# A change to a kernel

A Trainium2 kernel in Tile. Each change is traced through the code before it is run; then its result is given, and at the end why.

## The inputs

From the reference program:

~~~python
kernel_name = 'mk_decoder_preln_d2_seqx_r4_004f61'
~~~

The reference program's inputs, by name, type and shape:

~~~text
x: float32 [32, 100, 256]
ctx_768: float32 [32, 361, 192]
mask_BxS2_bk0: bool [32, 361]
mask_1x1xSxS2_bk0: bool [1, 1, 100, 361]
L0_attn_w_qkv: float32 [256, 768]
L0_attn_w_proj: float32 [256, 256]
L0_xattn_ln_x_g: float32 [192]
L0_xattn_ln_x_b: float32 [192]
L0_xattn_ln_l_g: float32 [256]
L0_xattn_ln_l_b: float32 [256]
L0_xattn_qn_g: float32 [64]
L0_xattn_kn_g: float32 [64]
L0_xattn_Wq: float32 [256, 256]
L0_xattn_Wkv: float32 [512, 192]
L0_xattn_Wlkv: float32 [512, 256]
L0_xattn_Wo: float32 [256, 256]
L0_xattn_bo: float32 [256]
L0_ffn_in_proj_w: float32 [768, 256]
L0_ffn_in_proj_b: float32 [768]
L0_ffn_out_proj_w: float32 [256, 256]
L0_ffn_out_proj_b: float32 [256]
L0_ffn_gate_w: float32 [8, 256]
L0_ffn_gate_b: float32 [8]
L0_ffn_expert_w: float32 [8, 256, 256]
L0_ffn_expert_b: float32 [8, 256]
L0_ffn_ln1_w: float32 [256]
L0_ffn_ln1_b: float32 [256]
L0_ffn_ln2_w: float32 [256]
L0_ffn_ln2_b: float32 [256]
L1_attn_wq: float32 [256, 256]
L1_attn_bq: float32 [256]
L1_attn_wk: float32 [256, 256]
L1_attn_bk: float32 [256]
L1_attn_wv: float32 [256, 256]
L1_attn_bv: float32 [256]
L1_attn_wo: float32 [256, 256]
L1_attn_bo: float32 [256]
L1_attn_w1: float32 [16, 256]
L1_attn_b1: float32 [256]
L1_attn_w2: float32 [256, 16]
L1_attn_b2: float32 [16]
L1_attn_hadamard: float32 [8, 8]
L1_attn_rot: float32 [16, 8, 3]
L1_xattn_ln_gamma: float32 [256]
L1_xattn_ln_beta: float32 [256]
L1_xattn_Wq: float32 [256, 1024]
L1_xattn_Wkv: float32 [192, 2048]
L1_xattn_Wo: float32 [1024, 256]
L1_xattn_bo: float32 [256]
L1_ffn_shared_w1: float32 [1024, 256]
L1_ffn_shared_w2: float32 [256, 1024]
L1_ffn_experts_w1: float32 [8, 1024, 256]
L1_ffn_experts_w2: float32 [8, 256, 1024]
L1_ffn_gate_w: float32 [8, 256]
~~~

## The kernel

This version passes the check below. Parts that the changes do not touch are left out, as marked.

~~~python
from contextlib import ExitStack
import numpy as np
import concourse.bass as bass
import concourse.tile as tile
from concourse import mybir
from concourse.masks import make_identity
from concourse._compat import with_exitstack
F32 = mybir.dt.float32
U8 = mybir.dt.uint8
U32 = mybir.dt.uint32
I32 = mybir.dt.int32
AF = mybir.ActivationFunctionType
ALU = mybir.AluOpType
AX = mybir.AxisListType
P = 128
B, T, D = 32, 100, 256
S2, DC = 361, 192
G = 4
NG = B // G
GT = G * T
H = 16
XH = 4
E = 8
HID = 1024
NTOK = B * T
NCH = NTOK // 128
# ... lines 27 to 31 left out
CCH = [(0, 128), (128, 128), (256, 105)]
# ... lines 33 to 37 left out
COLS = [
    ("x0_xg", 2), ("x0_xb", 2), ("x0_lg", 2), ("x0_lb", 2), ("x0_qg", 1), ("x0_kg", 1),
# ... lines 40 to 43 left out
    at, out = 0, {}
# ... lines 45 to 49 left out
COL_AT, N_COLS = places(COLS)
@with_exitstack
def kernel_body(ctx: ExitStack, tc: tile.TileContext, io: dict, out: bass.AP):
    nc = tc.nc
    const = ctx.enter_context(tc.tile_pool(name="const", bufs=1))
    small = ctx.enter_context(tc.tile_pool(name="small", bufs=3))
    dram = ctx.enter_context(tc.tile_pool(name="dram", bufs=1, space=bass.MemoryType.DRAM))
    psum = {}
    def share_psum(**bufs):
        for name in list(psum)[::-1]:
            psum.pop(name)[0].__exit__(None, None, None)
        for name, n in bufs.items():
            cm = tc.tile_pool(name=name, bufs=n, space=bass.MemoryType.PSUM)
            psum[name] = cm, cm.__enter__()
    share_psum(sc=2, mm=3, po=1)
    def sc_tile():
        return psum["sc"][1].tile([P, 2, 512], F32, tag="sc", name="sc")
    def mm_tile():
        return psum["mm"][1].tile([P, 512], F32, tag="mm", name="mm")
    def po_tile():
        return psum["po"][1].tile([P, 512], F32, tag="po", name="po")
    ident = const.tile([P, P], F32, name="ident")
    make_identity(nc, ident)
    neghalf = const.tile([P, G], F32, name="neghalf")
    nc.gpsimd.memset(neghalf, -0.5)
    half = const.tile([P, 8], F32, name="half")
    nc.gpsimd.memset(half, 0.5)
# ... lines 77 to 83 left out
    def row(name, n=T):
        a, b = ROW_AT[name]
        return rows[:n, a:b]
    def col(name, i=0, n=P):
        a, _ = COL_AT[name]
        return cols[:n, a + i : a + i + 1]
    def bc(ap, axis, n):
        ap = ap.unsqueeze(axis)
        shape = list(ap.shape)
        shape[axis] = n
        return ap.to_broadcast(shape)
    turn = [0]
    def evac(dst, src):
# ... lines 97 to 99 left out
        else:
            nc.scalar.copy(dst, src)
    def evac_affine(dst, src, scale=None, bias=None):
        turn[0] += 1
        if turn[0] % 2 == 0:
            nc.scalar.activation(
                dst, src, AF.Identity, bias=0.0 if bias is None else bias,
                scale=1.0 if scale is None else scale,
            )
        elif scale is None:
            nc.vector.tensor_scalar(dst, src, bias, None, ALU.add)
        elif bias is None:
            nc.vector.tensor_scalar(dst, src, scale, None, ALU.mult)
        else:
            nc.vector.tensor_scalar(dst, src, scale, bias, ALU.mult, ALU.add)
    def stats(src, n, np_=T, twice=False, tag=""):
        st = small.tile([P, G, 6], F32, tag="st", name="st")
        mv = norms.tile([P, G, 2], F32, tag="mv" + tag, name="mv")
        va = small.tile([P, G], F32, tag="va", name="va")
# ... lines 119 to 139 left out
    def transposed(dst, src, gain=None, bias=None, tiles=None):
        if tiles is None:
            ps = sc_tile()
            ps = [ps[:, 0, :], ps[:, 1, :]]
        else:
            ps = [tiles() for _ in range(2)]
        for c in range(2):
            for i in range(G):
                nc.tensor.transpose(
                    ps[c][:, i * T : (i + 1) * T], src[:, i, c * P : (c + 1) * P], ident[:T, :T]
                )
        for c in range(2):
            if gain is None:
                evac(dst[:, c, :], ps[c][:, :GT])
            else:
                evac_affine(dst[:, c, :], ps[c][:, :GT], col(gain, c), col(bias, c))
# ... lines 156 to 159 left out
    def in_order(more=mybir.EngineType.Pool):
# ... lines 161 to 166 left out
    def load_x(g):
        nc.sync.dma_start(xs[g], io["x"][g * G : (g + 1) * G].rearrange("b t d -> t b d"))
# ... lines 169 to 174 left out
    def close_weights(n):
        wt_open.pop(n).__exit__(None, None, None)
    def weight(pool, name, k, n, p=P):
        t = pool.tile([p, k // p, n], F32, tag=name, name=name)
        nc.sync.dma_start(t, io[name].rearrange("(c p) n -> p c n", p=p))
        return t
    def plain(pool, name, shape):
        t = pool.tile(shape, F32, tag=name, name=name)
        nc.sync.dma_start(t, io[name])
# ... lines 184 to 186 left out
    nc.scalar.dma_start(causal, io["causal"])
    a0_w = weight(w0, "a0_w", D, 768)
    nc.scalar.dma_start(cols, io["cols"])
    nc.scalar.dma_start(rows, io["rows"].to_broadcast([P, N_ROWS]))
# ... lines 191 to 193 left out
    def heads_attention(pool, w, wo, bias, norm, turn, res, fill):
        qTs, kTs, vas, sms, exs, eTs, backs, oTs, turned_ = {}, {}, {}, {}, {}, {}, {}, {}, {}
        def queries_or_keys(g, m):
            if m == 0:
                qTs[g] = pool.tile([P, 2, 2, GT], F32, tag="qT", name="qT")
                kTs[g] = pool.tile([P, 2, GT], F32, tag="kT", name="kT")
# ... lines 200 to 205 left out
            if m < 2:
                for e, keep in enumerate((col("even"), col("odd"))):
                    dst = qTs[g][:, e, c, :]
                    if e == 0:
                        nc.scalar.activation(
                            dst, ps[:, :GT], AF.Identity, scale=keep,
                            bias=0.0 if bias is None else qbias[:, c : c + 1],
                        )
                    elif bias is None:
                        nc.vector.tensor_scalar(dst, ps[:, :GT], keep, None, ALU.mult)
                    else:
                        nc.vector.tensor_scalar(
                            dst, ps[:, :GT], col(bias[0], c), keep, ALU.add, ALU.mult
                        )
            elif bias is None:
                nc.scalar.copy(kTs[g][:, c, :], ps[:, :GT])
            else:
                nc.scalar.activation(
                    kTs[g][:, c, :], ps[:, :GT], AF.Identity, bias=col(bias[1], c)
                )
        if bias is not None:
            qbias = pool.tile([P, 2], F32, name="qbias", bufs=1)
            for c in range(2):
                nc.vector.tensor_tensor(
                    qbias[:, c : c + 1], col(bias[0], c), col("even"), ALU.mult
                )
        def values(s):
# ... lines 233 to 243 left out
            if bias is None:
                nc.scalar.copy(v3[:, :, 0:16], p3)
            else:
                nc.vector.tensor_tensor(
                    v3[:, :, 0:16], p3, row(bias[2]).rearrange("p (h d) -> p h d", d=16), ALU.add
                )
            vas[s] = va
        def scores(s):
            g, i = s // G, s % G
            tok = slice(i * T, (i + 1) * T)
            both = [sc_tile() for _ in range(2)]
            for j in range(4):
                for r in range(4):
                    p0, c, e = 32 * r, j // 2, j % 2
                    nc.tensor.matmul(
                        both[r // 2][:T, r % 2, j * T : (j + 1) * T],
                        qTs[g][p0 : p0 + 32, e, c, tok], kTs[g][p0 : p0 + 32, c, tok],
                        start=True, stop=True,
                    )
            return both
        def masked(s, hf, ps):
            sm = pool.tile([T, 8, T], F32, tag="s", name="s", bufs=3)
            nc.vector.tensor_tensor(
                sm.rearrange("p (r j) k -> p r j k", r=2),
                ps[:T, :, :GT].rearrange("p r (j k) -> p r j k", k=T),
                bc(bc(causal, 1, 4), 1, 2), ALU.add,
            )
            sms[s, hf] = sm
        def lowered(s, hf):
            sm = sms[s, hf]
            nmx = small.tile([T, 8], F32, tag="nmx", name="nmx")
            nc.vector.tensor_reduce(nmx, sm, AX.X, ALU.max, negate=True)
            nc.gpsimd.tensor_tensor(sm, sm, bc(nmx, 2, T), ALU.add)
        def exponentials(s, hf):
            ex = pool.tile([T, 8, T], F32, tag="ex", name="ex", bufs=4)
            nc.scalar.activation(ex, sms.pop((s, hf)), AF.Exp, scale=0.25)
            exs[s, hf] = ex
        def turn_weights(s):
            for r in range(4):
                pt = mm_tile()
                for j in range(4):
                    nc.tensor.transpose(
                        pt[:T, j * T : (j + 1) * T], exs[s, r // 2][:, 4 * (r % 2) + j, :],
                        ident[:T, :T],
# ... lines 288 to 290 left out
                if r == 2:
                    nc.vector.tensor_copy(dst, pt[:T, :GT])
                else:
                    nc.scalar.copy(dst, pt[:T, :GT])
                eTs[s, r] = eT
            exs.pop((s, 0)), exs.pop((s, 1))
        def sums(s):
            po = po_tile()
            for r in range(4):
                for j in range(4):
                    h0 = (8 * (j // 2) + 2 * r + j % 2) * 17
                    nc.tensor.matmul(
                        po[32 * j : 32 * j + 32, r * T : (r + 1) * T], vas[s][:, h0 : h0 + 32],
                        eTs[s, r][:, j, :], start=True, stop=True, tile_position=(0, 32 * j),
                    )
            back = pool.tile([P, GT], F32, tag="back", name="back")
            nc.scalar.copy(back, po[:, :GT])
            backs[s] = back
            vas.pop(s)
        def divided(s):
            pt = mm_tile()
            for r in range(4):
                nc.tensor.transpose(
                    pt[:T, r * P : (r + 1) * P], backs[s][:, r * T : (r + 1) * T], ident
                )
            p3 = pt[:T, :].rearrange("p (h d) -> p h d", d=32)
            rc = small.tile([T, H], F32, tag="rc", name="rc")
            nc.vector.reciprocal(rc, p3[:, :, 16])
            o = pool.tile([T, H, 16], F32, tag="o", name="o")
            nc.vector.tensor_tensor(o, p3[:, :, 0:16], bc(rc, 2, 16), ALU.mult)
            backs[s] = o
        def turn_sums(s):
            pt = mm_tile()
            for c in range(2):
                nc.tensor.transpose(
                    pt[:, c * T : (c + 1) * T],
                    backs[s][:, 8 * c : 8 * c + 8, :].rearrange("p h d -> p (h d)"),
                    ident[:T, :T],
                )
            oT = pool.tile([P, 2, T], F32, tag="oT", name="oT")
            nc.scalar.copy(oT.rearrange("p c t -> p (c t)"), pt[:, : 2 * T])
            oTs[s] = oT
            backs.pop(s)
        def output(s):
            oT = oTs.pop(s)
# ... lines 336 to 338 left out
        with in_order():
# ... lines 340 to 345 left out
            ps = scores(0)
            for hf in range(2):
                masked(0, hf, ps[hf])
                lowered(0, hf)
                exponentials(0, hf)
            for part in range(3):
                norm(1, part)
            for s in range(B + 1 + fill.steps):
                g, i = s // G + 1, s % G
                more = s + 1 < B
                if more:
                    ps = scores(s + 1)
# ... lines 358 to 368 left out
                if 1 <= s <= B:
                    divided(s - 1)
                if more:
                    masked(s + 1, 1, ps[1])
                if s < B:
                    turn_weights(s)
                fill(s, 1)
                if more:
                    lowered(s + 1, 1)
                    values(s + 1)
                if 1 <= s <= B:
                    turn_sums(s - 1)
                if more:
                    exponentials(s + 1, 0)
                if s < B:
                    sums(s)
                fill(s, 2)
                if 1 <= s <= B:
                    output(s - 1)
                if more:
                    exponentials(s + 1, 1)
                if i == 3 and g + 1 < NG:
                    norm(g + 1, 2)
                fill(s, 3)
# ... lines 393 to 401 stand in the diff
        xns = {}
        def norm(g, part):
            if part == 0:
                xns[g] = stats(xs[g], G, tag="n")
            elif part == 1:
                xn = pool.tile([T, G, D], F32, tag="xn", name="xn")
                centered(xn, xs[g], G, xns[g])
                xns[g] = xn
        def turn_group(g):
            xT = pool.tile([P, 2, GT], F32, tag="xT", name="xT", bufs=3)
            transposed(xT, xns.pop(g), tiles=mm_tile)
            return xT, xT
        def res(s, ps):
            xi = xs[s // G][:, s % G, :]
            nc.vector.tensor_tensor(xi, xi, ps, ALU.add)
        def fill(s, part):
            pass
        fill.steps = 0
        heads_attention(pool, a0_w, a0_wo, None, norm, turn_group, res, fill)
    close_weights(0)
    w2 = open_weights(2)
    f0_w = weight(w2, "f0_w", D, 768)
    f0_wo = weight(w2, "f0_wo", D, D)
    f0_wg = weight(w2, "f0_wg", D, E)
    f0_we = weight(w2, "f0_we", D, E * D)
    f0_eb = plain(w2, "f0_eb", [E, D])
# ... lines 428 to 433 stand in the diff
            cb = fixed.tile([P, 3, DC], F32, tag=f"cb{n}", name=f"cb{n}")
            nc.gpsimd.memset(cb[96:128, 2, :], 0.0)
            cbuf.append(cb)
            mb = fixed.tile([T, NK], F32, tag=f"mb{n}", name=f"mb{n}")
            nc.gpsimd.memset(mb[:, S2:], 0.0)
            mbuf.append(mb)
        for n in range(3):
            kb = fixed.tile([P, 5, D], F32, tag=f"kb{n}", name=f"kb{n}")
            nc.gpsimd.memset(kb[96:128, 2:5, :], 0.0)
            kbuf.append(kb)
        gains = fixed.tile([P, 1], F32, name="gains")
        nc.vector.tensor_scalar(gains, col("x0_qg"), col("x0_kg"), -0.125, ALU.mult, ALU.mult)
        def latents(g, part):
            if part == 0:
                lns[g] = stats(xs[g], G, twice=True, tag="l")
            else:
                ln = pool.tile([T, G, D], F32, tag="ln", name="ln", bufs=1)
                centered(ln, xs[g], G, lns[g])
                lns[g] = ln
        def latents_turned(ln):
            lnT = pool.tile([P, 2, GT], F32, tag="lnT", name="lnT")
            transposed(lnT, ln, "x0_lg", "x0_lb", tiles=mm_tile)
            return lnT
        cbs, cns, cTs, kbs, kns, vbs, kTs, exs, eTs, oTs = {}, {}, {}, {}, {}, {}, {}, {}, {}, {}
        def context(b):
            cb = cbuf[b % 2]
            nc.sync.dma_start(
                cb[:, 0:2, :], io["ctx"][b, 0:256].rearrange("(c p) d -> p c d", p=P)
            )
            nc.sync.dma_start(cb[:105, 2, :], io["ctx"][b, 256:S2])
            cbs[b] = cb
        def context_normed(b, part):
            if part == 0:
                cns[b] = stats(cbs[b], 3, P, tag="c")
            else:
# ... lines 469 to 534 stand in the diff
            project(
                ps[:T, :], [lnT[:, c, tok] for c in range(2)],
                [x0_wl[:, c, 0:512] for c in range(2)],
            )
            nc.scalar.copy(kb[:T, 3:5, :].rearrange("p k d -> p (k d)"), ps[:T, :])
            ps = mm_tile()
            project(
                ps[:T, :D], [lnT[:, c, tok] for c in range(2)],
# ... lines 543 to 550 stand in the diff
            nc.vector.tensor_reduce(
                ss, kns[b].rearrange("p k (h d) -> p (k h) d", d=64), AX.X, ALU.add
            )
            rt = small.tile([P, 5 * XH], F32, tag="rt", name="rt")
            nc.gpsimd.tensor_tensor(
                rt, ss, half[:, 0:1].to_broadcast([P, 5 * XH]), ALU.pow
            )
            kns[b] = rt
        def keys_normed(b):
            rn = small.tile([P, 5 * XH], F32, tag="rn", name="rn")
            nc.vector.tensor_scalar(rn, kns[b], 0.125, 1e-8, ALU.mult, ALU.max)
            nc.vector.reciprocal(rn, rn)
            kn_ = pool.tile([P, 5, D], F32, tag="kn", name="kn")
            nc.gpsimd.tensor_tensor(
                kn_.rearrange("p k (h d) -> p (k h) d", d=64),
                kbs.pop(b).rearrange("p k (h d) -> p (k h) d", d=64), bc(rn, 2, 64), ALU.mult,
            )
            kns[b] = kn_
        def keys_turned(b, c):
            if c == 0:
                kTs[b] = [
                    pool.tile([P, 2, NK], F32, tag="kT", name="kT"),
                    pool.tile([P, 2, T], F32, tag="qT", name="qT"),
                ]
            kT, qT = kTs[b]
            kn_ = kns[b]
            pt = mm_tile()
            for k, (k0, kn) in enumerate(kch):
                nc.tensor.transpose(
                    pt[:, k0 : k0 + kn], kn_[:kn, k, c * P : (c + 1) * P], ident[:kn, :kn]
                )
            if c == 0:
                nc.scalar.copy(kT[:, c, :], pt[:, :NK])
                return
            nc.vector.tensor_copy(kT[:, c, :], pt[:, :NK])
            pt = mm_tile()
            for c in range(2):
                nc.tensor.transpose(
                    pt[:, c * T : (c + 1) * T], kn_[:T, 4, c * P : (c + 1) * P], ident[:T, :T]
                )
            nc.vector.tensor_scalar(
# ... lines 592 to 616 stand in the diff
                nc.vector.tensor_tensor_reduce(
                    s[:, e, :], ps[:T, e, :NK], mbuf[b % 2], 1.0, 3.4e38, ALU.add, ALU.min,
                    nmx[:, e : e + 1],
                )
                nc.scalar.activation(
# ... lines 622 to 634 stand in the diff
                eTs[b] = pool.tile([P, 4, XH, T], F32, tag="eT", name="eT", bufs=1)
            k0, kn = kch[k]
            pt = mm_tile()
            for h in range(XH):
                nc.tensor.transpose(
                    pt[:kn, h * T : (h + 1) * T], ex[:, h, k0 : k0 + kn], ident[:T, :T]
                )
            dst = eTs[b][:kn, k].rearrange("p h t -> p (h t)")
            if k == 1:
                nc.vector.tensor_copy(dst, pt[:kn, : XH * T])
            else:
                nc.scalar.copy(dst, pt[:kn, : XH * T])
# ... lines 647 to 653 stand in the diff
                        h = 2 * c + e
                        nc.tensor.matmul(
                            po[64 * e : 64 * e + 64, c * T : (c + 1) * T],
# ... lines 657 to 662 stand in the diff
        def output(b):
            oT = oTs.pop(b)
            ps = mm_tile()
            project(
                ps[:T, :D], [oT[:, c, :] for c in range(2)],
                [x0_wo[:, c, :] for c in range(2)],
            )
            xi = xs[b // G][:, b % G, :]
            nc.vector.tensor_tensor(xi, xi, ps[:T, :D], ALU.add)
            nc.gpsimd.tensor_tensor(xi, xi, row("x0_bo"), ALU.add)
        lns, lnTs = {}, {}
        def at(b, f, *args):
            if 0 <= b < B:
                f(b, *args)
        with in_order():
            for b in range(2):
                context(b)
            context_normed(0, 0)
            latents(0, 0)
            context_normed(0, 1)
            latents(0, 1)
            context_normed(1, 0)
# ... lines 685 to 716 stand in the diff
        idf = small.tile([P, G, 2], F32, tag="idf", name="idf")
        hot = small.tile([P, 2, G, 8], F32, tag="hot", name="hot")
        for i in range(n):
            nc.vector.max(top[:np_, i, :], val[:, i, :])
            nc.vector.max_index(idx[:np_, i, :], top[:np_, i, :], val[:, i, :])
        nc.vector.tensor_copy(idf[:np_, :n, :], idx[:np_, :n, 0:2])
        for k in range(2):
            nc.vector.tensor_tensor(
                hot[:np_, k, :n, :], bc(iota8[:np_], 1, n),
                idf[:np_, :n, k : k + 1].to_broadcast([np_, n, 8]), ALU.is_equal,
            )
        return top, hot
    close_weights(1)
    w3 = open_weights(3)
    a1_w = weight(w3, "a1_w", D, 768)
    a1_wo = weight(w3, "a1_wo", D, D)
    a1_w1 = w3.tile([P, 2, D], F32, name="a1_w1")
    nc.gpsimd.memset(a1_w1, 0.0)
    for r in range(4):
        for e in range(2):
            p0 = 32 * r + 16 * e
            nc.sync.dma_start(a1_w1[p0 : p0 + 16, e, :], io["a1_w1"])
# ... lines 739 to 746 left out
    with tc.tile_pool(name="f0", bufs=2) as pool:
        xls = {}
        xrs = {}
        def norm(g, part):
# ... lines 751 to 753 left out
            if part == 1:
# ... lines 755 to 759 left out
                nc.gpsimd.tensor_tensor(xr, xl, bc(rope[:, 0, :], 1, G), ALU.mult)
            xl, (xr, xw) = xls[g], xrs[g]
            xl2 = xl.rearrange("p g (d two) -> p g d two", two=2)
            xw2 = xw.rearrange("p g (d two) -> p g d two", two=2)
            sn2 = rope[:, 1, :].rearrange("p (d two) -> p d two", two=2)
            e = part - 1
            nc.gpsimd.tensor_tensor(
                xw2[:, :, :, e], xl2[:, :, :, 1 - e], bc(sn2[:, :, e], 1, G), ALU.mult
# ... lines 768 to 770 left out
        def turn_group(g):
            xrT = pool.tile([P, 2, GT], F32, tag="xrT", name="xrT")
            transposed(xrT, xrs.pop(g)[0], tiles=mm_tile)
# ... lines 774 to 781 left out
        def rows_of(g, part):
            xl = xls[g]
            if part == 0:
                nc.gpsimd.tensor_tensor(xl, xl, bc(row("f0_bo"), 1, G), ALU.add)
            elif part == 1:
                parts[g] = stats(xl, G, tag="r")
            else:
                x1 = pool.tile([T, G, D], F32, tag="x1", name="x1")
                centered(x1, xl, G, parts[g])
                nc.gpsimd.tensor_tensor(x1, x1, bc(row("f0_ln1w"), 1, G), ALU.mult)
                nc.gpsimd.tensor_tensor(x1, x1, bc(row("f0_ln1b"), 1, G), ALU.add)
                x1s[g] = x1
                xls.pop(g)
        def gating(g, part):
            if part == 0:
# ... lines 797 to 805 left out
                lg = small.tile([T, G, E], F32, tag="lg", name="lg")
                nc.vector.tensor_tensor(
                    lg, pg[:T, : G * E].rearrange("p (g e) -> p g e", e=E),
                    bc(row("f0_gb"), 1, G), ALU.add,
                )
                nmx = small.tile([T, G], F32, tag="nmg", name="nmg")
                nc.vector.tensor_reduce(nmx, lg, AX.X, ALU.max, negate=True)
                nc.vector.tensor_tensor(lg, lg, bc(nmx, 2, E), ALU.add)
# ... lines 814 to 816 left out
            lg = parts.pop(g)
            sm = small.tile([T, G], F32, tag="smg", name="smg")
            nc.vector.tensor_reduce(sm, lg, AX.X, ALU.add)
            nc.vector.reciprocal(sm, sm)
            gt = small.tile([T, G, E], F32, tag="gt", name="gt")
            nc.vector.tensor_tensor(gt, lg, bc(sm, 2, E), ALU.mult)
            _, hot = top2(pool, gt, G, row("iota", P))
            wt = small.tile([T, G, E], F32, tag="wt", name="wt")
# ... lines 825 to 827 left out
        def gates_turned(g):
            wt = wts[g][0]
            pw = mm_tile()
            for i in range(G):
                nc.tensor.matmul(
                    pw[:E, i * T : (i + 1) * T], wt[:, i, :], ident[:T, :T],
                    start=True, stop=True,
                )
            wtT = small.tile([E, GT], F32, tag="wtT", name="wtT", bufs=2)
# ... lines 837 to 860 left out
        def end(g, part):
# ... lines 862 to 865 left out
            centered(yo, x1s.pop(g), G, parts.pop((g, "end")))
            nc.gpsimd.tensor_tensor(yo, yo, bc(row("f0_ln2w"), 1, G), ALU.mult)
            nc.gpsimd.tensor_tensor(yo, yo, bc(row("f0_ln2b"), 1, G), ALU.add)
# ... lines 869 to 893 left out
    nc.sync.dma_start(x1_wa, io["x1_wkv"][0:P])
    x1_wbk = w4.tile([P, 4, P], F32, name="x1_wbk")
    x1_wbv = w4.tile([P, 1024], F32, name="x1_wbv")
    for e in range(2):
        half = slice(64 * e, 64 * e + 64)
        nc.sync.dma_start(
            x1_wbk[half],
            io["x1_wkv"][P:DC, 0:1024].rearrange("p (m e n) -> e p m n", e=2, n=P)[e],
        )
        nc.sync.dma_start(x1_wbv[half], io["x1_wkv"][P:DC, 1024:2048])
    x1_wo = weight(w4, "x1_wo", 1024, D)
    share_psum(sc=3, mm=2)
    with tc.tile_pool(name="a1", bufs=2) as pool, tc.tile_pool(name="a1p", bufs=1) as fixed:
        cs = fixed.tile([P, 2, 16], F32, name="cs")
        for k, shift in enumerate((np.pi / 2, 0.0)):
# ... lines 909 to 928 left out
        ps = mm_tile()
# ... lines 930 to 933 left out
        def project_group(g, part):
# ... lines 935 to 940 left out
            elif part < 4:
# ... lines 942 to 945 left out
                for i in range(G):
                    nc.tensor.transpose(
                        ps[:, i * T : (i + 1) * T], xns[g][:, i, c * P : (c + 1) * P],
                        ident[:T, :T],
                    )
                nc.vector.tensor_copy(xTs[g][:, c, :], ps[:, :GT])
            elif part < 8:
# ... lines 953 to 960 left out
                nc.vector.tensor_scalar(
                    qks[g][:, m // 2, m % 2, :], ps[:, :GT],
                    col(("a1_bq", "a1_bk")[m // 2], m % 2), None, ALU.add,
# ... lines 964 to 970 left out
            elif part == 9:
# ... lines 972 to 980 left out
                for c in range(2):
                    nc.vector.tensor_scalar(
                        vm[:, c, :], ps[:, c * G : (c + 1) * G], 1.0 / T, col("a1_bv", c),
# ... lines 984 to 986 left out
                nc.gpsimd.tensor_tensor(own, bc(vm, 3, 32), bc(a1_sel, 2, G), ALU.mult)
                vms[g] = own
            else:
                own = vms.pop(g)
# ... lines 991 to 998 left out
        def first(g, m, i):
            e, o = i % 2, i // 2
            both = [sc_tile() for _ in range(2)]
            for r in range(4):
                p0 = 32 * r
                nc.tensor.matmul(
                    both[r // 2][:, r % 2, :GT], a1_w1[p0 : p0 + 32, e, o * P : (o + 1) * P],
                    qks[g][p0 : p0 + 32, m // 2, m % 2, :], start=True, stop=True,
                )
            for r2 in range(2):
                h1 = pool.tile([P, 2, GT], F32, tag="h1", name="h1", bufs=10)
                nc.scalar.activation(h1, both[r2][:, :, :GT], AF.Tanh, bias=col("a1_b1", o))
                h1s[g, m, e, o, r2] = h1
        def second(g, m, i):
# ... lines 1013 to 1015 left out
            po = pos_[g, m, r2]
            for r in range(2):
                for e in range(2):
                    p0 = 32 * (2 * r + e)
                    nc.tensor.matmul(
                        po[p0 : p0 + 32, :GT], w2h[:, o, :], h1s.pop((g, m, e, o, r2))[:, r, :]
                        if r == 1 else h1s[g, m, e, o, r2][:, r, :],
                        start=(o == 0), stop=(o == 1), tile_position=(0, p0),
# ... lines 1024 to 1026 left out
            if r2 == 0 and m % 2 == 0:
                sqs[g, m // 2] = pool.tile([P, 4, GT], F32, tag="sq", name="sq")
            y = pool.tile([P, GT], F32, tag="y", name="y")
            nc.vector.tensor_scalar(y, pos_.pop((g, m, r2))[:, :GT], b2h, None, ALU.add)
            if g >= 2:
                squares(g, m, r2, y)
            ys[g, m, r2] = y
        def squares(g, m, r2, y):
            nc.vector.tensor_tensor(sqs[g, m // 2][:, 2 * (m % 2) + r2, :], y, y, ALU.mult)
        def rotated(g, m, r2):
            y = ys.pop((g, m, r2))
# ... lines 1038 to 1043 left out
            for i in range(G):
                n = q * 4 + 2 * g + i // 2
                tok = slice(i * T, (i + 1) * T)
                other = slice((i ^ 1) * T, ((i ^ 1) + 1) * T)
# ... lines 1048 to 1053 left out
            squares(g, m, r2, z)
        def head_sums(g, k):
            sq = sqs.pop((g, k))
            ps = mm_tile()
            for q in range(4):
                for i in range(G):
                    nc.tensor.matmul(
                        ps[32 * i : 32 * i + 32, :T], a1_sum[:, q, :],
                        sq[:, q, i * T : (i + 1) * T], start=(q == 0), stop=(q == 3),
                        tile_position=(0, 32 * i),
# ... lines 1064 to 1066 left out
        def attend(g, part):
            if part == 0:
                qq, pk = sums_.pop((g, 0)), sums_.pop((g, 1))
# ... lines 1070 to 1079 left out
                nc.vector.reciprocal(ratio, s)
                nc.vector.tensor_tensor(ratio, ratio, s, ALU.mult)
                one = pool.tile([P, T], F32, tag="one", name="one")
# ... lines 1083 to 1089 left out
            ps = sc_tile()
            for i in range(2):
                p0 = 32 * (i0 + i)
                nc.tensor.matmul(
                    ps[:T, i, :D], one[p0 : p0 + 16, :], mo[p0 : p0 + 16, :],
                    start=True, stop=True, tile_position=(p0, 0),
# ... lines 1096 to 1098 left out
            if part == 2:
                nc.gpsimd.tensor_tensor(xs[g], xs[g], bc(row("a1_bo"), 1, G), ALU.add)
                sums_.pop(g), mos.pop(g)
# ... lines 1102 to 1125 left out
    share_psum(sc=2, mm=4)
    close_weights(3)
    w5 = open_weights(5)
    def load_expert(e):
        w1 = w5.tile([P, 2, HID], F32, tag="w1", name="w1")
        nc.scalar.dma_start(w1, io["f1_w1"][e].rearrange("(c p) n -> p c n", p=P))
        w2 = w5.tile([P, 8, D], F32, tag="w2", name="w2")
        nc.scalar.dma_start(w2, io["f1_w2"][e].rearrange("(c p) n -> p c n", p=P))
        return w1, w2
# ... lines 1135 to 1140 left out
    nc.scalar.dma_start(wg, io["f1_wg"].rearrange("(c p) n -> p c n", p=P))
    pos = w5.tile([T, 2, B], U32, name="pos1")
    base = w5.tile([P, E], F32, name="base1")
    nc.vector.tensor_scalar(base, row("iota", P), float(RG), None, ALU.mult)
    before = w5.tile([T, 2, P], F32, name="before")
# ... lines 1146 to 1151 left out
    def gating(pool, g, part):
        own = slice(g * G, (g + 1) * G)
# ... lines 1154 to 1160 left out
        elif part == 2:
            gT = pool.tile([P, 2, GT], F32, tag="lnT", name="gT", bufs=1)
            transposed(gT, xs[g], tiles=mm_tile)
            gated[g] = gT
        elif part == 3:
# ... lines 1166 to 1172 left out
            lg = small.tile([T, G, E], F32, tag="lg", name="lg")
            nc.vector.tensor_copy(lg, pg[:T, : G * E].rearrange("p (g e) -> p g e", e=E))
            top, hots = top2(pool, lg, G, row("iota", P))
            df = small.tile([T, G], F32, tag="df", name="df")
# ... lines 1177 to 1191 left out
        elif part == 4:
            df, hots, hs, hc, hh = gated[g]
            g0 = small.tile([T, G], F32, tag="g0", name="g0")
            nc.vector.tensor_scalar_add(g0, df, 1.0)
            nc.vector.reciprocal(g0, g0)
            g1 = small.tile([T, G], F32, tag="g1", name="g1")
            nc.vector.tensor_tensor(g1, df, g0, ALU.mult)
            gates = xrows[g][:, :, D : D + E]
            nc.vector.tensor_tensor(gates, hots[:T, 0], bc(g0, 2, E), ALU.mult)
            nc.vector.tensor_tensor(hots[:T, 1], hots[:T, 1], bc(g1, 2, E), ALU.mult)
            nc.vector.tensor_tensor(gates, gates, hots[:T, 1], ALU.add)
        else:
            df, hots, hs, hc, hh = gated.pop(g)
# ... lines 1205 to 1217 left out
            at = w5.tile([T, G, E], F32, tag="at", name="at", bufs=2)
            nc.vector.tensor_tensor(
                at, pl[:T, :n].rearrange("p (i e) -> p i e", e=E), bc(base[:T], 1, G), ALU.add
# ... lines 1221 to 1233 left out
    with tc.tile_pool(name="x1", bufs=2) as pool, tc.tile_pool(name="x1p", bufs=1) as fixed:
        m8 = fixed.tile([T, S2], U8, name="m8")
        nc.sync.dma_start(m8, io["m1"])
        def context(b):
            cT = pool.tile([P, 2, S2], F32, tag="cT", name="cT", bufs=3)
            nc.sync.dma_start(cT[:, 0, :], io["ctxT"][b, 0:P])
            for e in range(2):
                nc.sync.dma_start(cT[64 * e : 64 * e + 64, 1, :], io["ctxT"][b, P:DC])
            return cT
        cTs = {b: context(b) for b in range(2)}
        mb = fixed.tile([T, S2], F32, name="mb1")
        nc.gpsimd.tensor_scalar(mb, m8, -BIG, BIG, ALU.mult, ALU.add)
        m32 = fixed.tile([T, S2], F32, name="m32")
        nc.gpsimd.tensor_copy(m32, m8)
        some = fixed.tile([T, 2], F32, name="some")
        nc.vector.tensor_reduce(some[:, 0:1], m32, AX.X, ALU.max)
        nc.vector.reciprocal(some[:, 1:2], some[:, 0:1])
# ... lines 1251 to 1259 left out
        def turned(ln):
            lnT = pool.tile([P, 2, GT], F32, tag="lnT", name="lnT", bufs=1)
            transposed(lnT, ln, "x1_g", "x1_b", tiles=mm_tile)
            return lnT
        def queries(qT, lnT, m):
            ps = mm_tile()
            project(
                ps[:, :GT], [x1_wq[:, k, m * P : (m + 1) * P] for k in range(2)],
                [lnT[:, k, :] for k in range(2)],
# ... lines 1269 to 1272 left out
        def keys(u, part):
            b, q4 = u // 4, u % 4
            cT = cTs[b]
            if part == 0:
                kTs[u] = [mm_tile() for _ in range(2)]
                for c in range(2):
                    m = 2 * q4 + c
                    nc.tensor.matmul(
                        kTs[u][c][:, :S2], x1_wa[:, m * P : (m + 1) * P], cT[:, 0, :],
# ... lines 1282 to 1284 left out
            ps = kTs[u]
            for c in range(2):
                half = slice(64 * c, 64 * c + 64)
                nc.tensor.matmul(
                    ps[c][:, :S2], x1_wbk[half, q4, :], cT[half, 1, :], start=False, stop=True
                )
            kT = kTs[u] = pool.tile([P, 2, S2], F32, tag="kT", name="kT")
            nc.scalar.copy(kT[:, 0, :], ps[0][:, :S2])
            nc.vector.tensor_copy(kT[:, 1, :], ps[1][:, :S2])
        def values(u, last, part):
            b, v0 = u // 4, 512 * (u % 4 // 2)
            cT, vb = cTs[b], vbs[u // 2]
            if last:
                k0, kn = CCH[2]
                parts = [(slice(k0, k0 + kn), kn, v0 + 256 * e, 256) for e in range(2)]
            else:
                parts = [(slice(k0, k0 + kn), kn, v0, 512) for k0, kn in CCH[:2]]
            if part == 0:
                held[u] = [mm_tile() for _ in range(2)]
            ps = held[u]
            for e, (at, kn, c0, n) in enumerate(parts):
                half = slice(64 * e, 64 * e + 64)
                if part == 0:
                    nc.tensor.matmul(
                        ps[e][:kn, :n], cT[:, 0, at], x1_wa[:, 1024 + c0 : 1024 + c0 + n],
                        start=True, stop=False,
                    )
                else:
                    nc.tensor.matmul(
                        ps[e][:kn, :n], cT[half, 1, at], x1_wbv[half, c0 : c0 + n],
# ... lines 1315 to 1318 left out
            if last:
                nc.scalar.copy(vb[2][:kn, :n], ps[0][:kn, :n])
                nc.vector.tensor_copy(vb[3][:kn, :n], ps[1][:kn, :n])
            else:
                nc.scalar.copy(vb[0], ps[0])
                nc.vector.tensor_copy(vb[1], ps[1])
        def scores(u, c):
# ... lines 1326 to 1345 left out
        def exponentials(u, c, e):
            (ex, sm), (s, nmx) = exs[u], lowered[u, c]
            nc.scalar.activation(
                ex[:, 2 * c + e, :], s[:, e, :], AF.Exp, bias=nmx[:, e : e + 1], scale=-1.0,
                accum_out=sm[:, 2 * c + e : 2 * c + e + 1],
            )
        def divided(u):
            ex, sm = exs[u]
            rc = small.tile([T, 4], F32, tag="rc4", name="rc4")
            nc.vector.reciprocal(rc, sm)
            nc.gpsimd.tensor_tensor(ex, ex, bc(rc, 2, S2), ALU.mult)
        def turn_weights(ex):
            eT = pool.tile([P, 3, 4, T], F32, tag="eT", name="eT", bufs=1)
            for k, (k0, kn) in enumerate(CCH):
                pt = mm_tile()
# ... lines 1361 to 1370 left out
        def sums(u, eT, vb, oT):
            q4, v0 = u % 4, 256 * (u % 2)
            po = mm_tile()
# ... lines 1374 to 1420 left out
        def weight_tiles():
            return (
                pool.tile([T, 4, S2], F32, tag="ex", name="ex", bufs=3),
                small.tile([T, 4], F32, tag="sm4", name="sm4"),
# ... lines 1425 to 1431 left out
        qTs, kTs, vbs, exs, oTs, held, lns, lowered = {}, {}, {}, {}, {}, {}, {}, {}
# ... lines 1433 to 1451 left out
        def turn_of(n):
# ... lines 1453 to 1482 left out
            if n >= 0:
                if n % 16 == 0:
                    oTs[n // 16] = pool.tile([P, 8, GT], F32, tag="oT", name="oT", bufs=1)
# ... lines 1486 to 1532 left out
    def first_matrix(t):
        e = nc.sync.value_load(number[0:1, t : t + 1], min_val=0, max_val=E - 1)
        w1 = blocks.tile([P, 2, HID], F32, tag="w1b", name="w1b", bufs=4)
# ... lines 1536 to 1541 left out
        at = nc.sync.value_load(rows_at[0:1, t : t + 1], min_val=0, max_val=E * RG)
# ... lines 1543 to 1552 left out
    with tc.tile_pool(name="f1s", bufs=2, side="right") as pool, in_order(SP):
# ... lines 1554 to 1557 left out
        def rows_of(n):
            cn = min(4, NCH - 4 * n)
# ... lines 1560 to 1565 left out
        def rows_turned(n):
            cn = min(4, NCH - 4 * n)
            xn = xns_.pop(n)
            xT = pool.tile([P, 2, 512], F32, tag="xT", name="xT")
            for c in range(2):
                pt = mm_tile()
# ... lines 1572 to 1714 left out
    with tc.tile_pool(name="f1u", bufs=2, side="right") as pool, in_order(SP):
        xgTs, hgTs, experts_ = {}, {}, {}
        def turned(t):
            pt = mm_tile()
# ... lines 1719 to 1726 left out
        def first(t):
            w1, xT = w1_of.pop(t), xgTs.pop(t)
# ... lines 1729 to 1740 left out
        def second(t):
            e, hT, xg = experts_.pop(t), hgTs.pop(t), xgs.pop(t)
            po = mm_tile()
# ... lines 1744 to 1786 left out
def _layout(a):
# ... lines 1788 to 1796 left out
    row = {
        "x0_bo": a["L0_xattn_bo"], "f0_bv": a["L0_ffn_in_proj_b"][512:],
        "f0_bo": a["L0_ffn_out_proj_b"], "f0_ln1w": a["L0_ffn_ln1_w"],
        "f0_ln1b": a["L0_ffn_ln1_b"], "f0_ln2w": a["L0_ffn_ln2_w"], "f0_ln2b": a["L0_ffn_ln2_b"],
        "f0_gb": a["L0_ffn_gate_b"], "a1_bo": a["L1_attn_bo"],
        "iota": np.arange(8, dtype=f),
    }
    col = {
# ... lines 1805 to 1862 left out
def kernel(**inputs):
# ... lines 1864 to 1866 left out
    arrays, io = {}, {}
    for name, v in _layout({k: np.asarray(v) for k, v in inputs.items()}).items():
        v = np.ascontiguousarray(v)
        arrays[f"in_{name}"] = v
        io[name] = nc.dram_tensor(
# ... lines 1872 to 1878 left out
~~~

## The check

Each version is built for the chip and then run in the instruction-level simulator with its race detector on. The run must end, and the outputs must be finite and agree with the reference within bounds. A version can fail by a data race, a semaphore race, a deadlock, NaN or inf, wrong values, a read of memory that it has not written, or a refusal by the build. The simulator fills memory that was never written with NaN and refuses most reads of bytes that still belong to an earlier tile. Tile gives a tile its slot at its first write; tiles of one tag take their slots in the order in which the code first writes them, while other ready work may be reordered; a deadlock over slots is found when the kernel is built.

## Change 1, to the kernel above

~~~diff
--- before.py
+++ after.py
@@ -393,9 +393,9 @@
     w1 = open_weights(1)
     x0_wa = w1.tile([P, 512], F32, name="x0_wa")
     nc.sync.dma_start(x0_wa, io["x0_wkv"][0:P])
-    x0_wb = w1.tile([P, D], F32, name="x0_wb")
+    x0_wb = w1.tile([P, 512], F32, name="x0_wb")
     for e in range(2):
-        nc.sync.dma_start(x0_wb[64 * e : 64 * e + 64], io["x0_wkv"][P:DC, e * D : (e + 1) * D])
+        nc.sync.dma_start(x0_wb[64 * e : 64 * e + 64], io["x0_wkv"][P:DC])
     x0_wl = weight(w1, "x0_wl", D, 768)
     x0_wo = weight(w1, "x0_wo", D, D)
     with tc.tile_pool(name="a0", bufs=2) as pool:
@@ -428,6 +428,7 @@
     rope = plain(w2, "rope", [T, 2, D])
     kch = CCH + [(S2, T)]
     NK = S2 + T
+    share_psum(sc=2, mm=4)
     with tc.tile_pool(name="x0", bufs=2) as pool, tc.tile_pool(name="x0p", bufs=1) as fixed:
         cbuf, kbuf, mbuf = [], [], []
         for n in range(2):
@@ -469,66 +470,61 @@
                 cn = pool.tile([P, 3, DC], F32, tag="cn", name="cn")
                 centered(cn, cbs.pop(b), 3, cns[b], P)
                 cns[b] = cn
-        def context_turned(b):
-            cn = cns.pop(b)
-            cT = pool.tile([P, 2, S2], F32, tag="cT", name="cT")
-            for c in range(2):
-                pt = mm_tile()
-                for k, (k0, kn) in enumerate(CCH):
-                    if c == 0:
-                        nc.tensor.transpose(
-                            pt[:, k0 : k0 + kn], cn[:kn, k, 0:P], ident[:kn, :kn]
-                        )
-                        continue
-                    for e in range(2):
-                        nc.tensor.matmul(
-                            pt[64 * e : 64 * e + 64, k0 : k0 + kn], cn[:kn, k, P:DC],
-                            ident[:kn, :kn], start=True, stop=True, tile_position=(0, 64 * e),
-                        )
-                nc.scalar.activation(
-                    cT[:, c, :], pt[:, :S2], AF.Identity, bias=col("x0_xb", c),
-                    scale=col("x0_xg", c),
-                )
-            cTs[b] = cT
-        def keys_values(b):
-            cT = cTs[b]
+        def context_turned(b, c):
+            if c == 0:
+                cTs[b] = pool.tile([P, 2, S2], F32, tag="cT", name="cT")
+            cn, cT = cns[b], cTs[b]
+            pt = mm_tile()
+            for k, (k0, kn) in enumerate(CCH):
+                if c == 0:
+                    nc.tensor.transpose(pt[:, k0 : k0 + kn], cn[:kn, k, 0:P], ident[:kn, :kn])
+                    continue
+                for e in range(2):
+                    nc.tensor.matmul(
+                        pt[64 * e : 64 * e + 64, k0 : k0 + kn], cn[:kn, k, P:DC],
+                        ident[:kn, :kn], start=True, stop=True, tile_position=(0, 64 * e),
+                    )
+            gain, bias = col("x0_xg", c), col("x0_xb", c)
+            if c == 0:
+                return lambda: nc.scalar.activation(
+                    cT[:, 0, :], pt[:, :S2], AF.Identity, bias=bias, scale=gain
+                )
+            cns.pop(b)
+            return lambda: nc.vector.tensor_scalar(
+                cT[:, 1, :], pt[:, :S2], gain, bias, ALU.mult, ALU.add
+            )
+        kvs = {}
+        def keys_values(b, part):
+            cT, both = cTs[b], slice(0, 2 * D)
+            if part == 0:
+                kvs[b] = [mm_tile() for _ in range(4)]
+            ps = kvs[b]
+            for n, (k, cols_) in enumerate(((0, both), (1, both), (2, slice(0, D)), (2, slice(D, 2 * D)))):
+                k0, kn = CCH[k]
+                out_ = ps[n][:kn, : cols_.stop - cols_.start]
+                if part == 0:
+                    nc.tensor.matmul(
+                        out_, cT[:, 0, k0 : k0 + kn], x0_wa[:, cols_], start=True, stop=False
+                    )
+                else:
+                    half = slice(64 * (n % 2), 64 * (n % 2) + 64)
+                    nc.tensor.matmul(
+                        out_, cT[half, 1, k0 : k0 + kn], x0_wb[half, cols_], start=False, stop=True
+                    )
+            if part == 0:
+                return
+            kvs.pop(b), cTs.pop(b)
+            kb, vb = kbs[b], vbs[b]
+            for n, copy in enumerate((nc.scalar.copy, nc.vector.tensor_copy)):
+                copy(kb[:, n, :], ps[n][:, :D])
+                copy(vb[:, n, :], ps[n][:, D:])
+            kn = CCH[2][1]
+            nc.scalar.copy(kb[:kn, 2, :], ps[2][:kn, :D])
+            nc.vector.tensor_copy(vb[:kn, 2, :], ps[3][:kn, :D])
+        def own_keys_values(b):
+            lnT = lnTs[b // G]
             kb = kbs[b] = kbuf[b % 3]
             vb = vbs[b] = pool.tile([P, 4, D], F32, tag="vb", name="vb", bufs=4)
-            ps = [mm_tile() for _ in range(2)]
-            at = [slice(k0, k0 + kn) for k0, kn in CCH[:2]]
-            for k in range(2):
-                for j in range(2):
-                    nc.tensor.matmul(
-                        ps[j][:, k * D : (k + 1) * D], cT[:, 0, at[k]],
-                        x0_wa[:, j * D : (j + 1) * D], start=True, stop=False,
-                    )
-                for j in range(2):
-                    half = slice(64 * j, 64 * j + 64)
-                    nc.tensor.matmul(
-                        ps[j][:, k * D : (k + 1) * D], cT[half, 1, at[k]], x0_wb[half],
-                        start=False, stop=True,
-                    )
-            nc.scalar.copy(kb[:, 0:2, :].rearrange("p k d -> p (k d)"), ps[0])
-            nc.vector.tensor_copy(vb[:, 0:2, :].rearrange("p k d -> p (k d)"), ps[1])
-        def keys_values_last(b):
-            cT, kb, vb = cTs.pop(b), kbs[b], vbs[b]
-            k0, kn = CCH[2]
-            at = slice(k0, k0 + kn)
-            ps = [mm_tile() for _ in range(2)]
-            for j in range(2):
-                nc.tensor.matmul(
-                    ps[j][:kn, :D], cT[:, 0, at], x0_wa[:, j * D : (j + 1) * D],
-                    start=True, stop=False,
-                )
-            for j in range(2):
-                half = slice(64 * j, 64 * j + 64)
-                nc.tensor.matmul(
-                    ps[j][:kn, :D], cT[half, 1, at], x0_wb[half], start=False, stop=True
-                )
-            nc.scalar.copy(kb[:kn, 2, :], ps[0][:kn, :D])
-            nc.vector.tensor_copy(vb[:kn, 2, :], ps[1][:kn, :D])
-        def own_keys_values(b):
-            kb, vb, lnT = kbs[b], vbs[b], lnTs[b // G]
             i = b % G
             tok = slice(i * T, (i + 1) * T)
             ps = mm_tile()
@@ -543,8 +539,9 @@
                 [x0_wl[:, c, 512:768] for c in range(2)],
             )
             nc.vector.tensor_copy(vb[:T, 3, :], ps[:T, :D])
+        def squares(b):
             sq = pool.tile([P, 5, D], F32, tag="sq", name="sq", bufs=1)
-            nc.scalar.activation(sq, kb, AF.Square)
+            nc.scalar.activation(sq, kbs[b], AF.Square)
             kns[b] = sq
         def roots(b):
             ss = small.tile([P, 5 * XH], F32, tag="ss", name="ss")
@@ -592,25 +589,34 @@
                 qT.rearrange("p c t -> p (c t)"), pt[:, : 2 * T], gains, None, ALU.mult
             )
             kns.pop(b)
-        def mask(b):
-            m8 = pool.tile([T, S2], U8, tag="m8", name="m8")
-            nc.sync.dma_start(m8, io["m0"][b : b + 1].to_broadcast([T, S2]))
+        m8s = {}
+        def mask(b, part):
+            if part == 0:
+                m8s[b] = pool.tile([T, S2], U8, tag="m8", name="m8")
+                nc.sync.dma_start(m8s[b], io["m0"][b : b + 1].to_broadcast([T, S2]))
+                return
+            m8 = m8s.pop(b)
             nc.gpsimd.tensor_scalar(mbuf[b % 2][:, :S2], m8, -BIG, BIG, ALU.mult, ALU.add)
+        scs = {}
         def scores(b, c):
-            if c == 0:
-                exs[b] = (
-                    pool.tile([T, XH, NK], F32, tag="ex", name="ex"),
-                    small.tile([T, XH], F32, tag="sm4", name="sm4"),
-                )
-            ex, sm = exs[b]
             kT, qT = kTs[b]
-            ps = sc_tile()
+            ps = scs[b, c] = sc_tile()
             for e in range(2):
                 p0 = 64 * e
                 nc.tensor.matmul(
                     ps[:T, e, :NK], qT[p0 : p0 + 64, c, :], kT[p0 : p0 + 64, c, :],
                     start=True, stop=True,
                 )
+            if c == 1:
+                kTs.pop(b)
+        def exponentials(b, c):
+            if c == 0:
+                exs[b] = (
+                    pool.tile([T, XH, NK], F32, tag="ex", name="ex"),
+                    small.tile([T, XH], F32, tag="sm4", name="sm4"),
+                )
+            ex, sm = exs[b]
+            ps = scs.pop((b, c))
             s = pool.tile([T, 2, NK], F32, tag="s", name="s")
             nmx = small.tile([T, 2], F32, tag="nmx", name="nmx")
             for e in range(2):
@@ -622,13 +628,12 @@
                     ex[:, 2 * c + e, :], s[:, e, :], AF.Exp, bias=nmx[:, e : e + 1], scale=-1.0,
                     accum_out=sm[:, 2 * c + e : 2 * c + e + 1],
                 )
-            if c == 1:
-                kTs.pop(b)
-        def divided(b):
+        def divided(b, c):
             ex, sm = exs[b]
-            rc = small.tile([T, XH], F32, tag="rc4", name="rc4")
-            nc.vector.reciprocal(rc, sm)
-            nc.gpsimd.tensor_tensor(ex, ex, bc(rc, 2, NK), ALU.mult)
+            two = slice(2 * c, 2 * c + 2)
+            rc = small.tile([T, 2], F32, tag="rc2", name="rc2")
+            nc.vector.reciprocal(rc, sm[:, two])
+            nc.gpsimd.tensor_tensor(ex[:, two], ex[:, two], bc(rc, 2, NK), ALU.mult)
         def turn_weights(b, k):
             ex = exs[b][0]
             if k == 0:
@@ -647,7 +652,7 @@
         def sums(b):
             eT, vb = eTs.pop(b), vbs.pop(b)
             exs.pop(b)
-            po = po_tile()
+            po = mm_tile()
             for c in range(2):
                 for k, (k0, kn) in enumerate(kch):
                     for e in range(2):
@@ -657,6 +662,9 @@
                             vb[:kn, k, h * 64 : (h + 1) * 64], eT[:kn, k, h, :],
                             start=(k == 0), stop=(k == 3), tile_position=(0, 64 * e),
                         )
+            oTs[b] = po
+        def sums_out(b):
+            po = oTs[b]
             oT = pool.tile([P, 2, T], F32, tag="oT", name="oT")
             nc.scalar.copy(oT.rearrange("p c t -> p (c t)"), po[:, : 2 * T])
             oTs[b] = oT
@@ -685,32 +693,41 @@
             lnTs[0] = latents_turned(lns.pop(0))
             for n in range(-4, B + 1):
                 at(n + 6, context)
-                at(n + 2, mask)
-                at(n + 1, scores, 0)
+                at(n + 2, mask, 0)
+                at(n + 2, squares)
+                at(n + 1, keys_turned, 0)
+                at(n, divided, 1)
+                at(n + 1, keys_turned, 1)
+                at(n - 1, output)
+                at(n + 3, own_keys_values)
+                at(n + 2, roots)
+                at(n + 5, context_normed, 1)
+                for k in range(4):
+                    at(n, turn_weights, k)
                 at(n + 2, keys_normed)
-                at(n + 3, keys_values)
-                at(n + 1, scores, 1)
-                at(n + 3, keys_values_last)
-                at(n + 5, context_normed, 1)
-                at(n + 3, own_keys_values)
-                at(n + 1, divided)
-                for k in range(2):
-                    at(n, turn_weights, k)
-                at(n + 3, roots)
-                for k in range(2, 4):
-                    at(n, turn_weights, k)
-                at(n + 6, context_normed, 0)
-                for c in range(2):
-                    at(n + 2, keys_turned, c)
+                at(n + 2, mask, 1)
+                if 0 <= n + 4 < B:
+                    context_turned(n + 4, 0)()
                 g = (n + 5) // G
                 if (n + 5) % G >= 2 and g + 1 < NG:
                     latents(g + 1, (n + 5) % G - 2)
-                at(n - 1, output)
-                at(n + 4, context_turned)
                 g = (n + 4) // G + 1
                 if (n + 4) % G == 3 and g < NG:
                     lnTs[g] = latents_turned(lns.pop(g))
+                at(n + 3, keys_values, 0)
+                at(n + 6, context_normed, 0)
+                at(n + 3, keys_values, 1)
+                for c in range(2):
+                    at(n + 1, scores, c)
                 at(n, sums)
+                out_ = context_turned(n + 4, 1) if 0 <= n + 4 < B else None
+                at(n + 1, exponentials, 0)
+                at(n, sums_out)
+                at(n + 1, exponentials, 1)
+                if out_:
+                    out_()
+                at(n + 1, divided, 0)
+    share_psum(sc=2, mm=3, po=1)
     def top2(pool, val, n, iota8, np_=T):
         top = small.tile([P, G, 8], F32, tag="top", name="top")
         idx = small.tile([P, G, 8], U32, tag="idx", name="idx")
~~~

### Trace

1. The hunks, in order.
 - `x0_wb` grows from [P, 256] to [P, 512]. Each 64-partition half now receives `io["x0_wkv"][P:DC]` in full.
 - `share_psum(sc=2, mm=4)` comes before the x0 pools, and `share_psum(sc=2, mm=3, po=1)` after them.
 - `context_turned` is split by c and returns its evacuation as a lambda; c=1 is evacuated on VectorE.
 - `keys_values` gets parts 0 and 1 over four mm tiles. `keys_values_last` goes. `own_keys_values` now picks `kb` and `vb`.
 - `squares` is cut from `own_keys_values`; `mask` is split; `exponentials` is cut from `scores`.
 - `divided(b, c)` works on two heads with the new tag `rc2` [T, 2].
 - `sums` writes an mm tile and `sums_out` evacuates it.
 - The loop body is reordered.

2. Weights. `x0_wa` takes `io["x0_wkv"][0:P]` into 512 columns, so a row of the source has 512 columns, and rows 128 to 191 give [64, 512] per half. Shapes agree. The space added is 1 KiB per partition for `x0_wb`, plus three small `rc2` slots. The total cannot be formed from the printed lines, and the growth is small.

3. PSUM banks. One sc tile is [P, 2, 512] fp32, which is two banks. Two of these plus four mm tiles make 4 + 4 = 8 banks, the whole of PSUM. Does anything in x0 still ask for `psum["po"]`? `sums` now says `po = mm_tile()`, and `output`, `keys_turned` and `turn_weights` use mm. After x0 the po pool is opened again. No KeyError follows.

4. `keys_values` by hand. The list gives n=0: chunk 0, columns 0:512; n=1: chunk 1, 0:512; n=2: chunk 2 (105 rows), 0:256; n=3: chunk 2, 256:512. Part 0 contracts 128 rows with `start=True, stop=False`. Part 1 contracts 64 rows of half n % 2 with `start=False, stop=True`.
 Are both halves of cT row 1 valid? The e loop writes the same 64 features to output partitions 0:64 and 64:128 of `pt`, and `gain, bias = col("x0_xg", c), col("x0_xb", c)` applies the same columns as before. Both halves of `x0_wb` hold all 512 columns, so either half gives the right product.
 The output is at most 512 fp32, one bank. Each bank holds a single accumulation group, so one start cannot clear another group's bits.
 The half-array matmuls of neighbouring n use different row tiles. The Trainium skill's PSUM page says that different row tiles must not write one bank at the same time; here ps[0] to ps[3] are four tiles, hence four banks.

5. Evacuation of the four. `copy(kb[:, n, :], ps[n][:, :D])` and the `vb` copy use one engine per bank: ScalarE for ps[0], VectorE for ps[1]. ps[2][:105, :256] goes to keys and ps[3][:105, :256] to values. All columns read were written.

6. First trips. At n=-4: `context(2)`, `context_normed(1, 1)`, `context_turned(0, 0)`, `context_normed(2, 0)`, `context_turned(0, 1)` and its `out_()`.
 At n=-3: `own_keys_values(0)` sets `kbs[0]`, `vbs[0]` with `lnTs[0]` from the prelude. Then `context_turned(1, 0)` and `keys_values(0, ...)`, which reads `cTs[0]` complete and pops it.
 At n=-2: `mask(0, 0)`, `squares(0)`, `own_keys_values(1)`, `roots(0)`, `keys_normed(0)`, `mask(0, 1)`.
 At n=-1: `keys_turned(0, 0)` and `(0, 1)` read the normed `kns[0]`, then `scores(0, ...)`, `exponentials(0, ...)`, `divided(0, 0)`.
 At n=0: `divided(0, 1)`, four `turn_weights(0, k)`, `sums(0)`, `sums_out(0)`. At n=1: `output(0)`. Every name exists before its use.

7. Does `squares` read unwritten bytes of `kb`? Slots 0 and 1 are full; slot 2 has rows 0:105 and slots 3 and 4 rows 0:100 from the copies, and `memset(kb[96:128, 2:5, :], 0.0)` covers the rest. The copies all precede `squares` by one trip.

8. Middle trip, n=8. cT: `cT[12]` is first written while `cT[11]` still awaits `keys_values(11)`; that is two, with bufs=2. cn: `cn[13]` and `cn[12]` are two, and `cn[11]` was last read in trip 7. vb: `own_keys_values(11)` opens the fourth beside 8, 9 and 10, and `sums(7)` released its own in trip 7. kbuf: batch 11 takes index 2, last used by batch 8, whose `kbs.pop` was in trip 6. cbuf: `context(14)` overwrites batch 12's, normed in trip 7. mbuf: `mask(10, 1)` overwrites index 0, read by `exponentials(8)` in trip 7. All fit.

9. Can the mm slots lock? Part 0 needs all four. Tiles written before it (`keys_turned`, `output`, `own_keys_values`, `turn_weights`, `context_turned(12, 0)`, sometimes `latents_turned`) are each evacuated earlier in the code. After part 1, only `po` and the c=1 `pt` are held, two of four; `sums_out` and `out_()` release both before the next trip's `keys_turned`. The sc pair is written by `scores` and released by the two `exponentials`. No tile waits for a later reader beyond its slots.

10. Latents. `latents(1, 0)` falls at n=-3, `(1, 1)` at n=-2, `lnTs[1]` at n=-1, first use by `own_keys_values(4)` at n=1. `lnTs[3]` at n=7 takes the slot of `lnTs[1]`, last read by batch 7 at n=4.

11. `divided(b, 0)` follows both `exponentials`, so `sm[:, 0:2]` is written; `divided(b, 1)` in the next trip precedes `turn_weights`. `bc(rc, 2, NK)` is [T, 2, 461], matching `ex[:, two]`; the GpSimd operands are SBUF. The VectorE evacuation of cT takes one PSUM tensor and two fp32 [P, 1] scalars, which is legal. In `sums`, the c=0 groups finish before c=1 starts in the shared bank, on other columns.

12. Last trips. At n=32 only `output(31)` runs.

13. Weighing. No fault was found. The riskiest new access is the four-tile `keys_values` beside deferred evacuations, closed by `share_psum(sc=2, mm=4)` and by every earlier mm tile being evacuated first. SBUF space remains the one unsummed item. The forecast is a pass.

Verdict before the run: it passes the check (chance of passing: 88 in 100).

### Result

The version passed the check. It also gave the right result on a Trainium2 chip.

## Why change 1 passed

A near version failed with a data race:

~~~text
PsumBankConflict: PSUM bank conflict (core 0): PE WRITE(mm_4062) and the earlier PE WRITE(mm_4062) both use PSUM bank 7, partitions 0-31, and nothing orders them: the earlier instruction is PE instruction #2012 and engine PE is only synchronized with PE instructions through #2008. PSUM collision: two Tensor Engine matmuls from different row tiles (stationary operands at SBUF partitions 0 and 64, tiling mode 64x128) write the same PSUM bank quadrant (partitions 0-127 and 0-127) without ordering. The PE array runs different row tiles of one tiling mode concurrently; on trn2 this is NRT error 1004 (PSUM_COLLISION) at 4 or more fp32 columns per matmul and silently wrong sums at 1-2 columns.
[cut]
~~~

From that version to this one:

~~~diff
--- before.py
+++ after.py
@@ -394,7 +394,7 @@
     x0_wa = w1.tile([P, 512], F32, name="x0_wa")
     nc.sync.dma_start(x0_wa, io["x0_wkv"][0:P])
-    x0_wb = w1.tile([P, D], F32, name="x0_wb")
+    x0_wb = w1.tile([P, 512], F32, name="x0_wb")
     for e in range(2):
-        nc.sync.dma_start(x0_wb[64 * e : 64 * e + 64], io["x0_wkv"][P:DC, e * D : (e + 1) * D])
+        nc.sync.dma_start(x0_wb[64 * e : 64 * e + 64], io["x0_wkv"][P:DC])
     x0_wl = weight(w1, "x0_wl", D, 768)
     x0_wo = weight(w1, "x0_wo", D, D)
@@ -496,30 +496,30 @@
         kvs = {}
         def keys_values(b, part):
-            cT = cTs[b]
+            cT, both = cTs[b], slice(0, 2 * D)
             if part == 0:
-                kvs[b] = [mm_tile() for _ in range(3)]
-            for k, (k0, kn) in enumerate(CCH):
+                kvs[b] = [mm_tile() for _ in range(4)]
+            ps = kvs[b]
+            for n, (k, cols_) in enumerate(((0, both), (1, both), (2, slice(0, D)), (2, slice(D, 2 * D)))):
+                k0, kn = CCH[k]
+                out_ = ps[n][:kn, : cols_.stop - cols_.start]
                 if part == 0:
                     nc.tensor.matmul(
-                        kvs[b][k][:kn, :], cT[:, 0, k0 : k0 + kn], x0_wa, start=True, stop=False
+                        out_, cT[:, 0, k0 : k0 + kn], x0_wa[:, cols_], start=True, stop=False
+                    )
+                else:
+                    half = slice(64 * (n % 2), 64 * (n % 2) + 64)
+                    nc.tensor.matmul(
+                        out_, cT[half, 1, k0 : k0 + kn], x0_wb[half, cols_], start=False, stop=True
                     )
             if part == 0:
                 return
-            ps = kvs.pop(b)
-            done = [0, 0, 0]
-            for k, e in ((0, 0), (1, 1), (2, 0), (0, 1), (1, 0), (2, 1)):
-                k0, kn = CCH[k]
-                half = slice(64 * e, 64 * e + 64)
-                done[k] += 1
-                nc.tensor.matmul(
-                    ps[k][:kn, e * D : (e + 1) * D], cT[half, 1, k0 : k0 + kn], x0_wb[half],
-                    start=False, stop=done[k] == 2,
-                )
+            kvs.pop(b), cTs.pop(b)
             kb, vb = kbs[b], vbs[b]
-            cTs.pop(b)
-            for k, copy in enumerate((nc.scalar.copy, nc.vector.tensor_copy, nc.scalar.copy)):
-                kn = CCH[k][1]
-                copy(kb[:kn, k, :], ps[k][:kn, :D])
-                copy(vb[:kn, k, :], ps[k][:kn, D:])
+            for n, copy in enumerate((nc.scalar.copy, nc.vector.tensor_copy)):
+                copy(kb[:, n, :], ps[n][:, :D])
+                copy(vb[:, n, :], ps[n][:, D:])
+            kn = CCH[2][1]
+            nc.scalar.copy(kb[:kn, 2, :], ps[2][:kn, :D])
+            nc.vector.tensor_copy(vb[:kn, 2, :], ps[3][:kn, :D])
         def own_keys_values(b):
             lnT = lnTs[b // G]
~~~

The easiest place to break was the 64-row second half of `keys_values`. Its stationary operand `cT[half, 1, k0 : k0 + kn]` starts at partition 0 or 64, so the two halves are different row tiles.

The deciding rule is stated by the message and by the Trainium skill's PSUM page: different row tiles must not write the same PSUM bank at the same time, and software has to order them. Two TensorE writes get only queue order.

What keeps it right is `half = slice(64 * (n % 2), 64 * (n % 2) + 64)` with `out_ = ps[n][...]`. Each of the four tiles receives exactly one half, and two live tiles never share a bank. This needs `x0_wb` at 512 columns, so that either half can produce every column of its bank.

The near version used three tiles and looped `((0, 0), (1, 1), (2, 0), (0, 1), (1, 0), (2, 1))`. Every `ps[k]` was therefore written from partition 0 and from partition 64, into columns `e * D : (e + 1) * D`. The message reports that: bank 7, partitions 0 and 64, mode 64x128. The pair is likely the two writes of chunk 0 or of chunk 1. Disjoint columns gave no protection. In the kernel before the change, `ps[j]` with half `j` kept one row tile per bank.

The trace in hindsight. The forecast was right. Step 4 decided it: it cites the row-tile rule and gives ps[0] to ps[3] four banks, with one half, `n % 2`, for each n. The recounts hold: 4 + 4 = 8 banks, NK = 461, and the trip-8 slots. Step 13 ranks the four-tile slot pressure as riskiest; the near version's run shows the row-tile rule of step 4 as the sharper edge. Step 2 left the SBUF total unformed because pools are not all printed; the pass settles that doubt, and the slot question of step 9, for the build.

To carry over. When a contraction of 64 rows is split over partition halves 0 and 64, list for each PSUM bank quadrant which halves write it; alternating halves in one tiling mode is safe only if no bank quadrant receives both without ordering, even in disjoint columns.
